# Region-routed attention, local window attention and a gated recurrence over 56x56 images

A Trainium2 kernel in Tile, and a series of changes to it. Each change is traced through the code, then its result is given.

The row loop runs over `rows`, seven window rows for each of `nb` images; `res` has 128 partitions for `TB` = 16 tokens of every image, so `nb` is 8. `region` gathers the four regions routed to each 8x8 region, keeps 32 of the 256 scores per query and adds the attention to the depthwise sum. The entries of `todo` project the previous row, run the 7-wide window attention and store residuals to `t2` and gate terms to `xg` in DRAM. `recurrence` reads those back 16 tokens at a time; each `step` puts the gate terms and the recurrent matmuls into PSUM, transposes them on VectorE and applies `Tanh` on ScalarE. Semaphores are derived from the order in which the code's accesses to each tile are traced, and `advance` traces recurrence steps between regions at higher priority.

## The inputs

The reference program's inputs, by name, type and shape:

~~~text
x: float32 [8, 56, 56, 256]
L0_conv_qkv_w: float32 [768, 256]
L0_conv_qkv_b: float32 [768]
L0_conv_lepe_w: float32 [256, 1, 3, 3]
L0_conv_lepe_b: float32 [256]
L0_conv_out_w: float32 [256, 256]
L0_conv_out_b: float32 [256]
L1_attn_Wq: float32 [256, 256]
L1_attn_bq: float32 [256]
L1_attn_Wk: float32 [256, 256]
L1_attn_bk: float32 [256]
L1_attn_Wv: float32 [256, 256]
L1_attn_bv: float32 [256]
L1_ffn_U_i: float32 [256, 256]
L1_ffn_V_i: float32 [256, 256]
L1_ffn_b_i: float32 [256]
L1_ffn_U_f: float32 [256, 256]
L1_ffn_V_f: float32 [256, 256]
L1_ffn_b_f: float32 [256]
L1_ffn_U_c: float32 [256, 256]
L1_ffn_V_c: float32 [256, 256]
L1_ffn_b_c: float32 [256]
L1_ffn_U_o: float32 [256, 256]
L1_ffn_V_o: float32 [256, 256]
L1_ffn_b_o: float32 [256]
~~~

## The kernel

This version passes the check below.

~~~python
from contextlib import ExitStack
import concourse.bass as bass
import concourse.tile as tile
from concourse import mybir
from concourse._compat import with_exitstack
from concourse.masks import make_identity
F32 = mybir.dt.float32
U32 = mybir.dt.uint32
AF = mybir.ActivationFunctionType
ALU = mybir.AluOpType
AX = mybir.AxisListType
PSUM = bass.MemoryType.PSUM
DRAM = bass.MemoryType.DRAM
SP = mybir.EngineType.SP
P = 128
C = 256
NWIN = 7
R = 8
W = NWIN * R
S = R * R
NREG = NWIN * NWIN
ROW = NWIN * S
N = NREG * S
HD = C // 8
TOPK = 4
KEYS = TOPK * S
ROUNDS = KEYS // 8 // 8
QB = 112
NQB = ROW // QB
NBLK = N // QB
HALO = 3
KB = QB + 2 * HALO
LINES = ROW + 2 * W
LEAD = QB + HALO
TB = 16
PRIORITY = 3000
GATES = 3
J = 4
UJ = C // J
GJ = GATES * UJ
SCALE = 1.0 / 16.0
REPLACED = -3.0e38
MASKED = -1.0e30
def _rsqrt(nc, out, var, eps, mhalf):
    nc.gpsimd.tensor_scalar(out, var, eps, None, ALU.add)
    nc.gpsimd.tensor_tensor(out, out, mhalf, ALU.pow)
def _halve(nc, t, views):
    for v in views:
        for g in (0, 2):
            w = v.rearrange("p (j g u) -> p j g u", g=GATES, u=UJ)[:, :, g, :]
            nc.vector.tensor_scalar(w, w, 0.5, None, ALU.mult)
@with_exitstack
def _layers(ctx: ExitStack, tc, a, out):
    x, xt, xh = a["x"], a["xt"], a["xh"]
    nc = tc.nc
    nb = x.shape[0]
    const = ctx.enter_context(tc.tile_pool(name="const", bufs=1))
    images_p = ctx.enter_context(tc.tile_pool(name="images", bufs=nb))
    rowp = ctx.enter_context(tc.tile_pool(name="row", bufs=2))
    keep = ctx.enter_context(tc.tile_pool(name="keep", bufs=2))
    one = ctx.enter_context(tc.tile_pool(name="one", bufs=1))
    work = ctx.enter_context(tc.tile_pool(name="work", bufs=3))
    two = ctx.enter_context(tc.tile_pool(name="two", bufs=2))
    small = ctx.enter_context(tc.tile_pool(name="small", bufs=6))
    image = ctx.enter_context(tc.tile_pool(name="image", bufs=1))
    rwork = ctx.enter_context(tc.tile_pool(name="r_work", bufs=3))
    dram = ctx.enter_context(tc.tile_pool(name="dram", bufs=1, space=DRAM))
    ps_sc = ctx.enter_context(tc.tile_pool(name="ps_sc", bufs=2, space=PSUM))
    ps_pt = ctx.enter_context(tc.tile_pool(name="ps_pt", bufs=1, space=PSUM))
    ps_av = ctx.enter_context(tc.tile_pool(name="ps_av", bufs=1, space=PSUM))
    ps_mm = ctx.enter_context(tc.tile_pool(name="ps_mm", bufs=2, space=PSUM))
    ps_r = ctx.enter_context(tc.tile_pool(name="ps_r", bufs=1, space=PSUM))
    def bank():
        return ps_mm.tile([P, 512], F32, name="mm")
    ident = const.tile([P, P + 32], F32, name="ident")
    nc.gpsimd.memset(ident, 0.0)
    make_identity(nc, ident[:, :P])
    mhalf = const.tile([P, NQB + 1], F32, name="mhalf")
    nc.vector.memset(mhalf, -0.5)
    grp = const.tile([P, P], F32, name="grp")
    nc.gpsimd.memset(grp, 0.125)
    for mult, base, step in ((1, 0, -8), (-1, 7, 8)):
        nc.gpsimd.affine_select(
            out=grp, in_=grp, compare_op=ALU.is_ge, fill=0.0, base=base,
            pattern=[[step, P // 8], [0, 8]], channel_multiplier=mult,
        )
    mask = const.tile([QB, 3, KB], F32, name="mask")
    nc.gpsimd.memset(mask, 0.0)
    for v in range(3):
        bounds = [(-1, 0, 1), (1, 2 * HALO, -1)]
        if v == 0:
            bounds.append((0, -HALO, 1))
        if v == 2:
            bounds.append((0, KB - HALO - 1, -1))
        for mult, base, step in bounds:
            nc.gpsimd.affine_select(
                out=mask[:, v, :], in_=mask[:, v, :], compare_op=ALU.is_ge, fill=MASKED,
                base=base, pattern=[[step, KB]], channel_multiplier=mult,
            )
    def load(name, shape, src):
        t = const.tile(shape, F32, name=name)
        nc.sync.dma_start(t, src)
        return t
    w0 = load("w0", [P, 2, 3 * C], a["w0t"].rearrange("(k p) o -> p k o", p=P))
    b0 = load("b0", [P, 6], a["b0c"])
    cw = load("cw", [P, 2, 9], a["lepe_w"].rearrange("(k p) t -> p k t", p=P))
    cb = load("cb", [P, 2], a["lepe_b"])
    wo = load("wo", [P, 2, C], a["wot"].rearrange("(k p) o -> p k o", p=P))
    w1 = load("w1", [P, 2, 3 * C], a["w1t"].rearrange("(k p) o -> p k o", p=P))
    b1 = load("b1", [P, 4], a["b1c"])
    wu = load("wu", [P, 2, GATES * C], a["ut"].rearrange("(k p) o -> p k o", p=P))
    bv0 = load("bv0", [QB, C], a["bv0"].to_broadcast((QB, C)))
    bo = load("bo", [QB, C], a["bo"].to_broadcast((QB, C)))
    bv1 = load("bv1", [KB, C], a["bv1"].to_broadcast((KB, C)))
    bu = load("bu", [QB, GATES * C], a["br"].to_broadcast((QB, GATES * C)))
    _halve(nc, wu, [wu[:, k, :] for k in range(2)])
    _halve(nc, bu, [bu])
    diag = const.tile([P, 2, 9, P], F32, name="diag")
    for k in range(2):
        for t in range(9):
            nc.vector.tensor_scalar(diag[:, k, t, :], ident[:, :P], cw[:, k, t : t + 1], None, ALU.mult)
    def norm_and_route(b, im):
        def chunk(p):
            xc = two.tile([P, 2, ROW], F32, name="xchunk")
            nc.sync.dma_start(
                xc, xt[b, :, p * ROW : (p + 1) * ROW].rearrange("(k q) s -> q k s", k=2)
            )
            return xc
        def stats(p):
            if p == 0:
                im["st"] = image.tile([P, 2, NWIN, 6], F32, name="gst")
                im["pool"] = image.tile([P, 2, NREG], F32, name="pool")
            xc = chunk(p)
            for k in range(2):
                nc.vector.bn_stats(im["st"][:, k, p, :], xc[:, k, :])
            nc.vector.tensor_reduce(
                im["pool"][:, :, p * NWIN : (p + 1) * NWIN],
                xc.rearrange("p k (n s) -> p k n s", s=S), AX.X, ALU.add,
            )
        def groups():
            st = im["st"]
            mv = image.tile([P, 2, 2], F32, name="gmv")
            for k in range(2):
                nc.vector.bn_aggr(mv[:, k, :], st[:, k].rearrange("p j s -> p (j s)"))
            im["gm"] = gm = images_p.tile([P, 2, 2], F32, name="gm")
            pm = bank()
            nc.tensor.matmul(pm[:, 0:2], grp, mv[:, :, 0], start=True, stop=True)
            nc.vector.tensor_copy(gm[:, 0, :], pm[:, 0:2])
            d = image.tile([P, 2], F32, name="gd")
            nc.vector.tensor_tensor(d, mv[:, :, 0], gm[:, 0, :], ALU.subtract)
            nc.vector.tensor_tensor(d, d, d, ALU.mult)
            nc.vector.tensor_tensor(d, d, mv[:, :, 1], ALU.add)
            pv = bank()
            nc.tensor.matmul(pv[:, 0:2], grp, d, start=True, stop=True)
            nc.vector.tensor_copy(gm[:, 1, :], pv[:, 0:2])
            im["rs"] = rs = images_p.tile([P, 2], F32, name="grs")
            _rsqrt(nc, rs, gm[:, 1, :], 1e-5, mhalf[:, 0:2])
        def route():
            pool = im["pool"]
            nc.vector.tensor_scalar(pool, pool, 1.0 / S, None, ALU.mult)
            normalize(im, pool)
            qk = image.tile([P, 4, NREG], F32, name="qkr")
            for m in range(4):
                pr = bank()
                for k in range(2):
                    nc.tensor.matmul(
                        pr[:, :NREG], w0[:, k, m * P : (m + 1) * P], pool[:, k, :],
                        start=(k == 0), stop=(k == 1),
                    )
                nc.scalar.activation(
                    qk[:, m, :], pr[:, :NREG], AF.Identity, bias=b0[:, m : m + 1]
                )
            pa = bank()
            for k in range(2):
                nc.tensor.matmul(
                    pa[:NREG, :NREG], qk[:, k, :], qk[:, 2 + k, :],
                    start=(k == 0), stop=(k == 1),
                )
            ar = image.tile([NREG, NREG], F32, name="ar")
            nc.vector.tensor_copy(ar, pa[:NREG, :NREG])
            top = image.tile([NREG, 8], F32, name="atop")
            im["idx"] = idx = images_p.tile([NREG, 8], U32, name="aidx")
            nc.vector.max(top, ar)
            nc.vector.max_index(idx, top, ar)
            im["kd"] = dram.tile([NREG, P, 2 * S], F32, name=f"kd{b}")
            im["vd"] = dram.tile([N, C], F32, name=f"vd{b}")
        def keys_values(p):
            xn = chunk(p)
            normalize(im, xn)
            ks = two.tile([P, NWIN, 2, S], F32, name="ks")
            for m in range(2):
                pk = bank()
                for k in range(2):
                    nc.tensor.matmul(
                        pk[:, :ROW], w0[:, k, C + m * P : C + (m + 1) * P],
                        xn[:, k, :], start=(k == 0), stop=(k == 1),
                    )
                nc.scalar.activation(
                    ks[:, :, m, :], pk[:, :ROW].rearrange("p (q s) -> p q s", s=S),
                    AF.Identity, bias=b0[:, 2 + m : 3 + m],
                )
            nc.sync.dma_start(
                im["kd"][p * NWIN : (p + 1) * NWIN].rearrange("q p s -> p q s"),
                ks.rearrange("p q k s -> p q (k s)"),
            )
            for i in range(NQB):
                pv = bank()
                for k in range(2):
                    nc.tensor.matmul(
                        pv[:QB, :C], xn[:, k, i * QB : (i + 1) * QB], w0[:, k, 2 * C :],
                        start=(k == 0), stop=(k == 1),
                    )
                vs = two.tile([QB, C], F32, name="vs")
                nc.scalar.copy(vs, pv[:QB, :C])
                nc.gpsimd.tensor_tensor(vs, vs, bv0, ALU.add)
                t0 = p * ROW + i * QB
                nc.sync.dma_start(im["vd"][t0 : t0 + QB], vs)
        return (
            [lambda p=p: stats(p) for p in range(NWIN)]
            + [groups, route]
            + [lambda p=p: keys_values(p) for p in range(NWIN)]
        )
    def normalize(im, t):
        for k in range(2):
            nc.vector.tensor_scalar(
                t[:, k, :], t[:, k, :], im["gm"][:, 0, k : k + 1], im["rs"][:, k : k + 1],
                ALU.subtract, ALU.mult,
            )
    def queries_and_lepe(b, p, im, row):
        def queries():
            row["xn"] = xn = one.tile([P, 2, LINES], F32, name="xn")
            nc.sync.dma_start(xn, xh[b, p].rearrange("(k q) s -> q k s", k=2))
            normalize(im, xn)
            row["q"] = q = rowp.tile([P, 2, ROW], F32, name="q")
            for m in range(2):
                pq = bank()
                for k in range(2):
                    nc.tensor.matmul(
                        pq[:, :ROW], w0[:, k, m * P : (m + 1) * P],
                        xn[:, k, :ROW], start=(k == 0), stop=(k == 1),
                    )
                nc.scalar.activation(
                    q[:, m, :], pq[:, :ROW], AF.Identity, bias=b0[:, m : m + 1]
                )
            row["v"] = v = rowp.tile([P, 2, R + 2, W + 2], F32, name="v")
            nc.gpsimd.memset(v[:, :, :, 0:1], 0.0)
            nc.gpsimd.memset(v[:, :, :, W + 1 :], 0.0)
            if p == 0:
                nc.gpsimd.memset(v[:, :, 0, 1 : W + 1], 0.0)
            if p == NWIN - 1:
                nc.gpsimd.memset(v[:, :, R + 1, 1 : W + 1], 0.0)
            row["sum"] = keep.tile([P, 2, R, W], F32, name="sum")
        def values(m):
            xn, v = row["xn"], row["v"]
            wv = w0[:, :, 2 * C + m * P : 2 * C + (m + 1) * P]
            bv = b0[:, 4 + m : 5 + m]
            pv = bank()
            for k in range(2):
                nc.tensor.matmul(
                    pv[:, :ROW], wv[:, k, :], xn[:, k, :ROW],
                    start=(k == 0), stop=(k == 1),
                )
            nc.scalar.activation(
                v[:, m, 1 : R + 1, 1 : W + 1].rearrange("p r (q s) -> p q r s", s=R),
                pv[:, :ROW].rearrange("p (q r s) -> p q r s", r=R, s=R),
                AF.Identity, bias=bv,
            )
            for near, lo, to in ((p - 1, ROW, 0), (p + 1, ROW + W, R + 1)):
                if not 0 <= near < NWIN:
                    continue
                ph = bank()
                for k in range(2):
                    nc.tensor.matmul(
                        ph[:, :W], wv[:, k, :], xn[:, k, lo : lo + W],
                        start=(k == 0), stop=(k == 1),
                    )
                nc.scalar.activation(v[:, m, to, 1 : W + 1], ph[:, :W], AF.Identity, bias=bv)
        def convolve(m):
            pl = bank()
            for t in range(9):
                nc.tensor.matmul(
                    pl[:, :ROW], diag[:, m, t, :],
                    row["v"][:, m, t // 3 : t // 3 + R, t % 3 : t % 3 + W],
                    start=(t == 0), stop=(t == 8),
                )
            nc.scalar.activation(
                row["sum"][:, m].rearrange("p r w -> p (r w)"), pl[:, :ROW], AF.Identity,
                bias=cb[:, m : m + 1],
            )
        return [
            queries,
            lambda: values(0),
            lambda: values(1),
            lambda: convolve(0),
            lambda: convolve(1),
        ]
    def region(n, qi, im, row):
        _, regs = nc.values_load_multi_w_load_instructions(
            im["idx"][n : n + 1, 0:TOPK], engines=[SP], min_val=0, max_val=NREG - 1,
            skip_runtime_bounds_check_because="max_index returns places in 49 columns",
        )
        kg = work.tile([P, TOPK, 2, S], F32, name="kg")
        vg = work.tile([P, 2, C], F32, name="vg")
        for j, reg in enumerate(regs):
            nc.sync.dma_start(
                kg[:, j].rearrange("p k s -> p (k s)"),
                im["kd"][bass.ds(reg, 1)].rearrange("o p s -> p (o s)"),
            )
            nc.sync.dma_start(
                vg[(j % 2) * S : (j % 2 + 1) * S, j // 2, :], im["vd"][bass.ds(reg * S, S), :]
            )
        av = ps_av.tile([P, 2, S], F32, name="av")
        for g in range(4):
            rows = slice(g * HD, (g + 1) * HD)
            sc = ps_sc.tile([P, KEYS], F32, name="sc")
            for k in range(2):
                nc.tensor.matmul(
                    sc[k * S : (k + 1) * S, :], row["q"][rows, k, qi * S : (qi + 1) * S],
                    kg[rows, :, k, :], start=True, stop=True,
                )
            top = small.tile([P, ROUNDS, 8], F32, name="top")
            left = work.tile([P, KEYS], F32, name="left")
            src = sc
            for r in range(ROUNDS):
                nc.vector.max(top[:, r, :], src)
                nc.vector.match_replace(left, top[:, r, :], src, REPLACED)
                src = left
            nmax = small.tile([P, 1], F32, name="nmax")
            nc.gpsimd.tensor_scalar(nmax, top[:, 0, 0:1], -SCALE, None, ALU.mult)
            pe = work.tile([P, KEYS], F32, name="pe")
            nc.scalar.activation(pe, sc, AF.Exp, bias=nmax, scale=SCALE)
            tot = small.tile([P, 1], F32, name="tot")
            nc.vector.scalar_tensor_tensor(
                pe, left, REPLACED, pe, ALU.is_equal, ALU.mult, accum_out=tot
            )
            inv = small.tile([P, 1], F32, name="inv")
            nc.vector.reciprocal(inv, tot)
            nc.scalar.activation(pe, pe, AF.Copy, scale=inv)
            pt = ps_pt.tile([P, 2, P], F32, name="pt")
            for jj in range(2):
                nc.tensor.transpose(pt[:, jj, :], pe[:, jj * P : (jj + 1) * P], ident[:, :P])
            pts = work.tile([P, 2, P], F32, name="pts")
            nc.scalar.copy(pts, pt)
            for k in range(2):
                for jj in range(2):
                    nc.tensor.matmul(
                        av[rows, k, :], vg[:, jj, k * P + g * HD : k * P + (g + 1) * HD],
                        pts[:, jj, k * S : (k + 1) * S], start=(jj == 0), stop=(jj == 1),
                    )
        def add():
            cols = slice(qi * R, (qi + 1) * R)
            nc.vector.tensor_tensor(
                row["sum"][:, :, :, cols], av.rearrange("p k (r s) -> p k r s", s=R),
                row["sum"][:, :, :, cols], ALU.add,
            )
        return add
    def layer_norm(i, src, mv, rs):
        xl = two.tile([QB, C], F32, name="xln")
        nc.vector.tensor_scalar(
            xl, src, mv[:, i, 0:1], rs[:, i : i + 1], ALU.subtract, ALU.mult
        )
        pt = bank()
        for k in range(2):
            nc.tensor.transpose(
                pt[:, k * QB : (k + 1) * QB], xl[:, k * P : (k + 1) * P], ident[:QB, :QB]
            )
        return pt[:, : 2 * QB].rearrange("p (k t) -> p k t", t=QB)
    def project(b, p, im, row):
        def begin():
            row["x1"] = x1 = keep.tile([QB, NQB, C], F32, name="x1")
            row["xc"] = keep.tile([P, 2, LEAD + ROW + HALO], F32, name="xc")
            row["st"] = small.tile([QB, NQB, 6], F32, name="st")
            row["mv"] = small.tile([QB, NQB, 2], F32, name="mv")
            nc.sync.dma_start(
                x1, x[b, p * ROW : (p + 1) * ROW, :].rearrange("(i t) c -> t i c", t=QB)
            )
            for i in range(NQB):
                nc.gpsimd.tensor_tensor(x1[:, i, :], x1[:, i, :], bo, ALU.add)
        def block(i):
            x1, st, mv = row["x1"], row["st"], row["mv"]
            po = bank()
            for k in range(2):
                nc.tensor.matmul(
                    po[:QB, :C],
                    row["sum"][:, k].rearrange("p r w -> p (r w)")[:, i * QB : (i + 1) * QB],
                    wo[:, k, :], start=(k == 0), stop=(k == 1),
                )
            nc.vector.tensor_tensor(x1[:, i, :], po[:QB, :C], x1[:, i, :], ALU.add)
            nc.vector.bn_stats(st[:, i, :], x1[:, i, :])
            nc.vector.bn_aggr(mv[:, i, :], st[:, i, :])
        def end():
            x1, xc, mv = row["x1"], row["xc"], row["mv"]
            rs = small.tile([QB, NQB], F32, name="rs")
            _rsqrt(nc, rs, mv[:, :, 1], 1e-5, mhalf[:QB, :NQB])
            for i in range(NQB):
                nc.scalar.copy(
                    xc[:, :, LEAD + i * QB : LEAD + (i + 1) * QB],
                    layer_norm(i, x1[:, i, :], mv, rs),
                )
            if p == 0:
                nc.gpsimd.memset(xc[:, :, LEAD - HALO : LEAD], 0.0)
            else:
                nc.gpsimd.tensor_copy(xc[:, :, :LEAD], im["xl"])
            if p == NWIN - 1:
                nc.gpsimd.memset(xc[:, :, LEAD + ROW :], 0.0)
            else:
                im["xl"] = images_p.tile([P, 2, LEAD], F32, name="xl")
                nc.gpsimd.tensor_copy(im["xl"], xc[:, :, ROW : ROW + LEAD])
        return [begin] + [lambda i=i: block(i) for i in range(NQB)] + [end]
    def window_attention(b, p, im, row):
        lo = 0 if p else 1
        hi = NQB + 1 if p == NWIN - 1 else NQB
        def queries_keys():
            xc = row["xc"]
            c0, c1 = lo * QB, hi * QB + 2 * HALO
            row["q1"] = q1 = one.tile([P, 2, LEAD + ROW], F32, name="q1")
            row["k1"] = k1 = one.tile([P, 2, LEAD + ROW + HALO], F32, name="k1")
            for off, t, a0, a1 in ((0, q1, c0 + HALO, c1 - HALO), (2, k1, c0, c1)):
                for m in range(2):
                    for f in range(a0, a1, 512):
                        g = min(f + 512, a1)
                        pq = bank()
                        for k in range(2):
                            nc.tensor.matmul(
                                pq[:, : g - f], w1[:, k, (off + m) * P : (off + m + 1) * P],
                                xc[:, k, f:g], start=(k == 0), stop=(k == 1),
                            )
                        nc.scalar.activation(
                            t[:, m, f:g], pq[:, : g - f], AF.Identity,
                            bias=b1[:, off + m : off + m + 1],
                        )
            row["t2"] = one.tile([QB, NQB + 1, C], F32, name="t2")
            row["st2"] = small.tile([QB, NQB + 1, 6], F32, name="st2")
            row["mv2"] = small.tile([QB, NQB + 1, 2], F32, name="mv2")
        def block(i):
            xc, to = row["xc"], row["t2"]
            x1 = row["x1"][:, i - 1, :] if i else im["x1l"]
            n = NQB * p + i - 1
            pv = bank()
            for k in range(2):
                nc.tensor.matmul(
                    pv[:KB, :C], xc[:, k, i * QB : i * QB + KB], w1[:, k, 2 * C :],
                    start=(k == 0), stop=(k == 1),
                )
            v1 = two.tile([KB, C], F32, name="v1")
            nc.scalar.copy(v1, pv[:KB, :C])
            nc.gpsimd.tensor_tensor(v1, v1, bv1, ALU.add)
            ps = bank()
            for k in range(2):
                nc.tensor.matmul(
                    ps[:QB, :KB], row["q1"][:, k, HALO + i * QB : HALO + (i + 1) * QB],
                    row["k1"][:, k, i * QB : i * QB + KB], start=(k == 0), stop=(k == 1),
                )
            s1 = two.tile([QB, KB], F32, name="s1")
            nc.vector.scalar_tensor_tensor(
                s1, ps[:QB, :KB], SCALE, mask[:, 0 if n == 0 else 2 if n == NBLK - 1 else 1, :],
                ALU.mult, ALU.add,
            )
            nmax = small.tile([QB, 1], F32, name="nmax1")
            nc.vector.tensor_reduce(nmax, s1, AX.X, ALU.max, negate=True)
            tot = small.tile([QB, 1], F32, name="tot1")
            nc.scalar.activation(s1, s1, AF.Exp, bias=nmax, accum_out=tot)
            inv = small.tile([QB, 1], F32, name="inv1")
            nc.vector.reciprocal(inv, tot)
            pt = bank()
            nc.tensor.transpose(pt[:KB, :QB], s1, ident[:QB, :QB])
            p1 = two.tile([KB, QB], F32, name="p1")
            nc.scalar.copy(p1, pt[:KB, :QB])
            po = bank()
            nc.tensor.matmul(po[:QB, :C], p1, v1, start=True, stop=True)
            nc.vector.scalar_tensor_tensor(
                to[:, i, :], po[:QB, :C], inv, x1, ALU.mult, ALU.add
            )
            nc.vector.bn_stats(row["st2"][:, i, :], to[:, i, :])
            nc.vector.bn_aggr(row["mv2"][:, i, :], row["st2"][:, i, :])
        def begin_gates():
            row["rs2"] = small.tile([QB, NQB + 1], F32, name="rs2")
            _rsqrt(
                nc, row["rs2"][:, lo:hi], row["mv2"][:, lo:hi, 1], 1e-5, mhalf[:QB, lo:hi]
            )
            for i in range(lo, hi):
                n = NQB * p + i - 1
                nc.sync.dma_start(t2[n][:, b, :], row["t2"][:, i, :])
            if p < NWIN - 1:
                im["x1l"] = images_p.tile([QB, C], F32, name="x1l")
                nc.gpsimd.tensor_copy(im["x1l"], row["x1"][:, NQB - 1, :])
        def gates(i):
            xl = two.tile([P, 2, QB], F32, name="xlT")
            nc.scalar.copy(xl, layer_norm(i, row["t2"][:, i, :], row["mv2"], row["rs2"]))
            gs = two.tile([QB, GATES * C], F32, name="gs")
            for f, g in ((0, 2 * C), (2 * C, 3 * C)):
                pg = bank()
                for k in range(2):
                    nc.tensor.matmul(
                        pg[:QB, : g - f], xl[:, k, :], wu[:, k, f:g],
                        start=(k == 0), stop=(k == 1),
                    )
                nc.scalar.copy(gs[:, f:g], pg[:QB, : g - f])
            nc.gpsimd.tensor_tensor(gs, gs, bu, ALU.add)
            nc.sync.dma_start(xg[NQB * p + i - 1][:, b, :], gs)
        return (
            [queries_keys]
            + [lambda i=i: block(i) for i in range(lo, hi)]
            + [begin_gates]
            + [lambda i=i: gates(i) for i in range(lo, hi)]
        )
    t2 = [dram.tile([QB, nb, C], F32, name=f"t2d{n}") for n in range(NBLK)]
    xg = [dram.tile([QB, nb, GATES * C], F32, name=f"xgd{n}") for n in range(NBLK)]
    V = load("r_v", [P, 2, GATES * C], a["vt"].rearrange("k p m -> p k m"))
    _halve(nc, V, [V[:, k, :] for k in range(2)])
    nc.vector.tensor_scalar(V, V, 0.5, None, ALU.mult)
    state = {
        "h": const.tile([P, 2, 1, nb], F32, name="r_h0"),
        "hc": const.tile([P, 2, nb], F32, name="r_hc0"),
    }
    for t in state.values():
        nc.vector.memset(t, 0.0)
    state["h"] = state["h"][:, :, 0, :]
    def compact(t):
        return t.rearrange("p (c x) -> p c x", x=32)[:, :, :nb]
    def recurrence(blk):
        n, lo = divmod(blk * TB, QB)
        own = {}
        def begin():
            own["gin"] = gin = rwork.tile([P, GATES * C], F32, name="r_gin", bufs=2)
            own["res"] = res = rwork.tile([P, C], F32, name="r_res", bufs=2)
            own["hs"] = rwork.tile([P, 2, TB, nb], F32, name="r_hs", bufs=2)
            nc.sync.dma_start(gin, xg[n][lo : lo + TB].rearrange("t b g -> (t b) g"))
            nc.sync.dma_start(res, t2[n][lo : lo + TB].rearrange("t b g -> (t b) g"))
        def step(t):
            gin, hs, h, hc = own["gin"], own["hs"], state["h"], state["hc"]
            pic = ps_r.tile([P, 2 * UJ], F32, name="r_pic")
            po = ps_r.tile([P, UJ], F32, name="r_po")
            parts = ((pic, 0, 2 * UJ), (po, 2 * UJ, UJ))
            for to, f, w in parts:
                for j in range(J):
                    nc.tensor.matmul(
                        to[32 * j : 32 * j + 32, :], ident[:, nb * t : nb * t + 32],
                        gin[:, j * GJ + f : j * GJ + f + w],
                        start=True, stop=False, skip_group_check=True,
                    )
            for to, f, w in parts:
                for k in range(2):
                    for j in range(J):
                        nc.tensor.matmul(
                            to[32 * j : 32 * j + nb, :], h[:, k, :],
                            V[:, k, j * GJ + f : j * GJ + f + w],
                            start=False, stop=(k == 1), skip_group_check=True,
                        )
            tic = rwork.tile([P, 2 * UJ], F32, name="r_tic")
            nc.vector.transpose(tic, pic)
            ig = rwork.tile([P, 4, nb], F32, name="r_ig")
            nc.scalar.activation(ig, compact(tic), AF.Tanh)
            to_ = rwork.tile([P, UJ], F32, name="r_to")
            nc.vector.transpose(to_, po)
            og = rwork.tile([P, 2, nb], F32, name="r_og")
            nc.scalar.activation(og, compact(to_), AF.Tanh)
            m = rwork.tile([P, 2, nb], F32, name="r_m")
            nc.vector.scalar_tensor_tensor(
                m, ig[:, 0:2, :], 1.0, ig[:, 2:4, :], ALU.add, ALU.mult
            )
            c = rwork.tile([P, 2, nb], F32, name="r_c")
            nc.vector.scalar_tensor_tensor(c, hc, 0.5, m, ALU.mult, ALU.add)
            tch = rwork.tile([P, 2, nb], F32, name="r_tc")
            nc.scalar.activation(tch, c, AF.Tanh, scale=0.5)
            hn = hs[:, :, t, :]
            nc.vector.scalar_tensor_tensor(hn, og, 1.0, tch, ALU.add, ALU.mult)
            state["h"] = hn
            state["hc"] = hc = rwork.tile([P, 2, nb], F32, name="r_hc")
            nc.gpsimd.tensor_tensor(hc, hn, c, ALU.mult)
        def end():
            hs, res = own["hs"], own["res"]
            pt = bank()[:, : 2 * P].rearrange("p (k q) -> p k q", k=2)
            r = res.rearrange("p (j k u) -> p k j u", j=J, k=2)
            for k in range(2):
                nc.tensor.transpose(
                    pt[:, k, :], hs[:, k].rearrange("p t b -> p (t b)"), ident[:, :P]
                )
            for k in range(2):
                nc.vector.scalar_tensor_tensor(
                    r[:, k], pt[:, k, :].rearrange("p (j u) -> p j u", j=J), 0.5, r[:, k],
                    ALU.mult, ALU.add,
                )
            nc.sync.dma_start(
                out[:, blk * TB : (blk + 1) * TB, :].rearrange("b t c -> t b c"), res
            )
        return [begin] + [lambda t=t: step(t) for t in range(TB)] + [end]
    rows = [(b, p) for p in range(NWIN) for b in range(nb)]
    images = [{} for _ in range(nb)]
    state_of = [{} for _ in rows]
    def after(g):
        b, p = rows[g]
        im, row = images[b], state_of[g]
        return project(b, p, im, row) + window_attention(b, p, im, row)
    steps = []
    ready = 0
    def advance(n):
        with tc.high_priority(offset=PRIORITY):
            for s in steps[:n]:
                s()
        del steps[:n]
    norm = norm_and_route(0, images[0])
    for s in norm + queries_and_lepe(0, 0, images[0], state_of[0]):
        s()
    add = None
    for g, (b, p) in enumerate(rows):
        todo = after(g - 1) if g else []
        if p == 0 and b + 1 < nb:
            todo += norm_and_route(b + 1, images[b + 1])
        if g + 1 < len(rows):
            nb_, np_ = rows[g + 1]
            todo += queries_and_lepe(nb_, np_, images[nb_], state_of[g + 1])
        if p and b == 1:
            blocks = (NQB * p - 1) * QB // TB
            for k in range(ready, blocks):
                steps += recurrence(k)
            ready = blocks
            rate = -(-len(steps) // (NWIN * nb))
        for qi in range(NWIN):
            done = region(p * NWIN + qi, qi, images[b], state_of[g])
            if add is not None:
                add()
            add = done
            n = -(-len(todo) // (NWIN - qi))
            for s in todo[:n]:
                s()
            todo = todo[n:]
            if steps:
                advance(rate)
    add()
    for s in after(len(rows) - 1):
        s()
    for k in range(ready, N // TB):
        steps += recurrence(k)
    advance(len(steps))
def _body(tc, a, out):
    _layers(tc, a, out)
def _layout(i):
    import numpy as np
    i = {k: np.asarray(v) for k, v in i.items()}
    x = i["x"]
    b = x.shape[0]
    regions = x.reshape(b, NWIN, R, NWIN, R, C).transpose(0, 5, 1, 3, 2, 4)
    u, v, bg = (
        np.stack([np.atleast_2d(i[f"L1_ffn_{n}_{g}"]) for g in "ico"], 1) for n in "UVb"
    )
    u, v, bg = (
        w.reshape(-1, GATES, J, UJ).transpose(0, 2, 1, 3).reshape(-1, GATES * C)
        for w in (u, v, bg)
    )
    v = v.reshape(J, 2, 32, GATES * C).transpose(1, 0, 2, 3).reshape(2, P, GATES * C)
    cm = x.transpose(0, 3, 1, 2)
    xh = np.zeros((b, NWIN, C, LINES), np.float32)
    xh[..., :ROW] = regions.reshape(b, C, NWIN, ROW).transpose(0, 2, 1, 3)
    for p in range(NWIN):
        if p:
            xh[:, p, :, ROW : ROW + W] = cm[:, :, p * R - 1, :]
        if p < NWIN - 1:
            xh[:, p, :, ROW + W :] = cm[:, :, (p + 1) * R, :]
    a = {
        "xt": regions.reshape(b, C, N),
        "xh": xh,
        "x": x.reshape(b, N, C),
        "w0t": i["L0_conv_qkv_w"].T,
        "b0c": i["L0_conv_qkv_b"].reshape(6, P).T,
        "bv0": i["L0_conv_qkv_b"][None, 2 * C :],
        "lepe_w": i["L0_conv_lepe_w"].reshape(C, 9),
        "lepe_b": i["L0_conv_lepe_b"].reshape(2, P).T,
        "wot": i["L0_conv_out_w"].T,
        "bo": i["L0_conv_out_b"][None],
        "w1t": np.concatenate([i["L1_attn_W" + n].T for n in "qkv"], 1),
        "b1c": np.concatenate([i["L1_attn_bq"], i["L1_attn_bk"]]).reshape(4, P).T,
        "bv1": i["L1_attn_bv"][None],
        "ut": u,
        "vt": v,
        "br": bg,
    }
    return {k: np.ascontiguousarray(v) for k, v in a.items()}
def kernel(**inputs):
    import concourse.bacc as bacc
    from concourse.bass_utils import run_bass_kernel_spmd
    arrays = _layout(inputs)
    nc = bacc.Bacc("TRN2", target_bir_lowering=False, num_devices=1)
    aps = {
        n: nc.dram_tensor(n, v.shape, mybir.dt.from_np(v.dtype), kind="ExternalInput").ap()
        for n, v in arrays.items()
    }
    out = nc.dram_tensor("out", arrays["x"].shape, F32, kind="ExternalOutput").ap()
    with tile.TileContext(nc) as tc:
        _body(tc, aps, out)
    r = run_bass_kernel_spmd(nc, [arrays], core_ids=[0])
    return r.results[0]["out"].reshape(inputs["x"].shape)
~~~

## The check

Each version is built for the chip and then run in the instruction-level simulator with its race detector on. The run must end, and the outputs must be finite and agree with the reference within bounds. A version can fail by a data race (a PSUM bank conflict among them), a semaphore race, a deadlock, NaN or inf, wrong values, a read of memory that it has not written, or a refusal by the build. The simulator fills memory that was never written with NaN and refuses most reads of bytes that still belong to an earlier tile. Tile gives a tile its slot at its first write; tiles of one tag take their slots in the order in which the code first writes them, while other ready work may be reordered; a deadlock over slots is found when the kernel is built.

## Change 1, to the kernel above

~~~diff
--- before.py
+++ after.py
@@ -33,6 +33,8 @@
 LINES = ROW + 2 * W
 LEAD = QB + HALO
 TB = 16
+XB = 8
+SLOTS = 4
 PRIORITY = 3000
 GATES = 3
 J = 4
@@ -338,7 +340,7 @@
             nc.scalar.activation(pe, pe, AF.Copy, scale=inv)
             pt = ps_pt.tile([P, 2, P], F32, name="pt")
             for jj in range(2):
-                nc.tensor.transpose(pt[:, jj, :], pe[:, jj * P : (jj + 1) * P], ident[:, :P])
+                nc.tensor.transpose(pt[:, jj, :], pe[:, jj * P : (jj + 1) * P], ident)
             pts = work.tile([P, 2, P], F32, name="pts")
             nc.scalar.copy(pts, pt)
             for k in range(2):
@@ -497,7 +499,10 @@
                     )
                 nc.scalar.copy(gs[:, f:g], pg[:QB, : g - f])
             nc.gpsimd.tensor_tensor(gs, gs, bu, ALU.add)
-            nc.sync.dma_start(xg[NQB * p + i - 1][:, b, :], gs)
+            nc.sync.dma_start(
+                xg[NQB * p + i - 1][:, b].rearrange("j t g -> t j g"),
+                gs.rearrange("t (j g) -> t j g", g=GJ),
+            )
         return (
             [queries_keys]
             + [lambda i=i: block(i) for i in range(lo, hi)]
@@ -516,30 +521,51 @@
     for t in state.values():
         nc.vector.memset(t, 0.0)
     state["h"] = state["h"][:, :, 0, :]
+    gins = [const.tile([P, XB, GJ], F32, name=f"r_gin{i}") for i in range(2)]
+    for t in gins:
+        nc.gpsimd.memset(t, 0.0)
+    pics = ps_r.tile([P, SLOTS, 2 * UJ], F32, name="r_pic")
+    pos = ps_r.tile([P, SLOTS, UJ], F32, name="r_po")
+    for t in (pics, pos):
+        t = t.rearrange("p s u -> p (s u)")
+        nc.tensor.matmul(
+            t, gins[0].rearrange("p t g -> p (t g)")[:, :P], wu[:, 0, : t.shape[1]],
+            start=True, stop=True, skip_group_check=True,
+        )
+    made = {"tokens": 0, "loaded": 0, "pic": 0, "po": 0}
+    def load_terms(end):
+        while made["loaded"] < min(end, made["tokens"]):
+            t = made["loaded"]
+            n, lo = divmod(t, QB)
+            for j in range(J):
+                nc.sync.dma_start(
+                    gins[t // XB % 2][32 * j : 32 * j + nb], xg[n][j, :, lo : lo + XB, :]
+                )
+            made["loaded"] += XB
+    def place_terms(end, name):
+        to, f, w = {"pic": (pics, 0, 2 * UJ), "po": (pos, 2 * UJ, UJ)}[name]
+        while made[name] < min(end, made["loaded"]):
+            t = made[name]
+            gin, s = gins[t // XB % 2], t % SLOTS
+            nc.scalar.copy(to[:, s : s + 2, :], gin[:, t % XB : t % XB + 2, f : f + w])
+            made[name] += 2
     def compact(t):
         return t.rearrange("p (c x) -> p c x", x=32)[:, :, :nb]
     def recurrence(blk):
         n, lo = divmod(blk * TB, QB)
         own = {}
         def begin():
-            own["gin"] = gin = rwork.tile([P, GATES * C], F32, name="r_gin", bufs=2)
             own["res"] = res = rwork.tile([P, C], F32, name="r_res", bufs=2)
             own["hs"] = rwork.tile([P, 2, TB, nb], F32, name="r_hs", bufs=2)
-            nc.sync.dma_start(gin, xg[n][lo : lo + TB].rearrange("t b g -> (t b) g"))
             nc.sync.dma_start(res, t2[n][lo : lo + TB].rearrange("t b g -> (t b) g"))
         def step(t):
-            gin, hs, h, hc = own["gin"], own["hs"], state["h"], state["hc"]
-            pic = ps_r.tile([P, 2 * UJ], F32, name="r_pic")
-            po = ps_r.tile([P, UJ], F32, name="r_po")
-            parts = ((pic, 0, 2 * UJ), (po, 2 * UJ, UJ))
-            for to, f, w in parts:
-                for j in range(J):
-                    nc.tensor.matmul(
-                        to[32 * j : 32 * j + 32, :], ident[:, nb * t : nb * t + 32],
-                        gin[:, j * GJ + f : j * GJ + f + w],
-                        start=True, stop=False, skip_group_check=True,
-                    )
-            for to, f, w in parts:
+            hs, h, hc = own["hs"], state["h"], state["hc"]
+            at = blk * TB + t
+            load_terms(at // XB * XB + 2 * XB)
+            for name in ("pic", "po"):
+                place_terms(at + 1, name)
+            pic, po = pics[:, at % SLOTS, :], pos[:, at % SLOTS, :]
+            for to, f, w in ((pic, 0, 2 * UJ), (po, 2 * UJ, UJ)):
                 for k in range(2):
                     for j in range(J):
                         nc.tensor.matmul(
@@ -555,6 +581,7 @@
             nc.vector.transpose(to_, po)
             og = rwork.tile([P, 2, nb], F32, name="r_og")
             nc.scalar.activation(og, compact(to_), AF.Tanh)
+            place_terms(at + 3, "pic")
             m = rwork.tile([P, 2, nb], F32, name="r_m")
             nc.vector.scalar_tensor_tensor(
                 m, ig[:, 0:2, :], 1.0, ig[:, 2:4, :], ALU.add, ALU.mult
@@ -563,6 +590,7 @@
             nc.vector.scalar_tensor_tensor(c, hc, 0.5, m, ALU.mult, ALU.add)
             tch = rwork.tile([P, 2, nb], F32, name="r_tc")
             nc.scalar.activation(tch, c, AF.Tanh, scale=0.5)
+            place_terms(at + 3, "po")
             hn = hs[:, :, t, :]
             nc.vector.scalar_tensor_tensor(hn, og, 1.0, tch, ALU.add, ALU.mult)
             state["h"] = hn
@@ -615,12 +643,11 @@
             for k in range(ready, blocks):
                 steps += recurrence(k)
             ready = blocks
+            made["tokens"] = (NQB * p - 1) * QB
             rate = -(-len(steps) // (NWIN * nb))
         for qi in range(NWIN):
             done = region(p * NWIN + qi, qi, images[b], state_of[g])
-            if add is not None:
-                add()
-            add = done
+            done()
             n = -(-len(todo) // (NWIN - qi))
             for s in todo[:n]:
                 s()
~~~

The change copies gate terms from `gins` into standing `pics` and `pos` slots, reshapes the `xg` store, passes all of `ident` to a transpose, and calls `done()` right after each region. Two things are to be checked: whether the allocated shapes of `ident` and `xg` fit every use, and whether `add` and `made["tokens"]` hold what the code after the row loop needs.

`ident` keeps its allocation `const.tile([P, P + 32], F32, name="ident")`, 160 columns, and `region` now passes all of it. A transpose is `in.T @ identity`, so the output has 160 columns, while `pt[:, jj, :]` has 128. `xg` also keeps `[QB, nb, GATES * C]`: `[:, b]` has two axes for a rearrange that names three, and `xg[n][j, :, lo : lo + XB, :]` puts four indices on three axes. Neither shape fits its new use.

`add = None` stands before the row loop and the diff removes `add = done`, so the `add()` after the loop calls `None`. `made["tokens"]` is last set at `p` = 6, to 23 x 112 = 2576, while the steps after the loop run to `N` = 3136. The last 560 tokens would not be loaded.

All of these except the transpose lie later. `gates` needs `g` of at least 1, the recurrence steps need `p` of at least 1, and the rest follows the loop. At `g` = 0, `qi` = 0, `region` reaches the 160-against-128 transpose, and the build refuses it.

Verdict: the build refuses it.

Result: the version was refused by the build.

~~~text
AssertionError: matmul output free dimension mismatch: expected 160 (rhs free dimension), but got 128
  line 717, in kernel: _body(tc, aps, out)
  line 664, in _body: _layers(tc, a, out)
  line 649, in _layers: done = region(p * NWIN + qi, qi, images[b], state_of[g])
  line 343, in region: nc.tensor.transpose(pt[:, jj, :], pe[:, jj * P : (jj + 1) * P], ident)
~~~

## Change 2, to the kernel above

~~~diff
--- before.py
+++ after.py
@@ -33,6 +33,8 @@
 LINES = ROW + 2 * W
 LEAD = QB + HALO
 TB = 16
+XB = 8
+SLOTS = 4
 PRIORITY = 3000
 GATES = 3
 J = 4
@@ -72,9 +74,8 @@
     ps_r = ctx.enter_context(tc.tile_pool(name="ps_r", bufs=1, space=PSUM))
     def bank():
         return ps_mm.tile([P, 512], F32, name="mm")
-    ident = const.tile([P, P + 32], F32, name="ident")
-    nc.gpsimd.memset(ident, 0.0)
-    make_identity(nc, ident[:, :P])
+    ident = const.tile([P, P], F32, name="ident")
+    make_identity(nc, ident)
     mhalf = const.tile([P, NQB + 1], F32, name="mhalf")
     nc.vector.memset(mhalf, -0.5)
     grp = const.tile([P, P], F32, name="grp")
@@ -118,7 +119,7 @@
     diag = const.tile([P, 2, 9, P], F32, name="diag")
     for k in range(2):
         for t in range(9):
-            nc.vector.tensor_scalar(diag[:, k, t, :], ident[:, :P], cw[:, k, t : t + 1], None, ALU.mult)
+            nc.vector.tensor_scalar(diag[:, k, t, :], ident, cw[:, k, t : t + 1], None, ALU.mult)
     def norm_and_route(b, im):
         def chunk(p):
             xc = two.tile([P, 2, ROW], F32, name="xchunk")
@@ -338,7 +339,7 @@
             nc.scalar.activation(pe, pe, AF.Copy, scale=inv)
             pt = ps_pt.tile([P, 2, P], F32, name="pt")
             for jj in range(2):
-                nc.tensor.transpose(pt[:, jj, :], pe[:, jj * P : (jj + 1) * P], ident[:, :P])
+                nc.tensor.transpose(pt[:, jj, :], pe[:, jj * P : (jj + 1) * P], ident)
             pts = work.tile([P, 2, P], F32, name="pts")
             nc.scalar.copy(pts, pt)
             for k in range(2):
@@ -497,7 +498,10 @@
                     )
                 nc.scalar.copy(gs[:, f:g], pg[:QB, : g - f])
             nc.gpsimd.tensor_tensor(gs, gs, bu, ALU.add)
-            nc.sync.dma_start(xg[NQB * p + i - 1][:, b, :], gs)
+            nc.sync.dma_start(
+                xg[NQB * p + i - 1][:, b].rearrange("j t g -> t j g"),
+                gs.rearrange("t (j g) -> t j g", g=GJ),
+            )
         return (
             [queries_keys]
             + [lambda i=i: block(i) for i in range(lo, hi)]
@@ -505,7 +509,7 @@
             + [lambda i=i: gates(i) for i in range(lo, hi)]
         )
     t2 = [dram.tile([QB, nb, C], F32, name=f"t2d{n}") for n in range(NBLK)]
-    xg = [dram.tile([QB, nb, GATES * C], F32, name=f"xgd{n}") for n in range(NBLK)]
+    xg = [dram.tile([J, nb, QB, GJ], F32, name=f"xgd{n}") for n in range(NBLK)]
     V = load("r_v", [P, 2, GATES * C], a["vt"].rearrange("k p m -> p k m"))
     _halve(nc, V, [V[:, k, :] for k in range(2)])
     nc.vector.tensor_scalar(V, V, 0.5, None, ALU.mult)
@@ -516,30 +520,51 @@
     for t in state.values():
         nc.vector.memset(t, 0.0)
     state["h"] = state["h"][:, :, 0, :]
+    gins = [const.tile([P, XB, GJ], F32, name=f"r_gin{i}") for i in range(2)]
+    for t in gins:
+        nc.gpsimd.memset(t, 0.0)
+    pics = ps_r.tile([P, SLOTS, 2 * UJ], F32, name="r_pic")
+    pos = ps_r.tile([P, SLOTS, UJ], F32, name="r_po")
+    for t in (pics, pos):
+        t = t.rearrange("p s u -> p (s u)")
+        nc.tensor.matmul(
+            t, gins[0].rearrange("p t g -> p (t g)")[:, :P], wu[:, 0, : t.shape[1]],
+            start=True, stop=True, skip_group_check=True,
+        )
+    made = {"tokens": 0, "loaded": 0, "pic": 0, "po": 0}
+    def load_terms(end):
+        while made["loaded"] < min(end, made["tokens"]):
+            t = made["loaded"]
+            n, lo = divmod(t, QB)
+            for j in range(J):
+                nc.sync.dma_start(
+                    gins[t // XB % 2][32 * j : 32 * j + nb], xg[n][j, :, lo : lo + XB, :]
+                )
+            made["loaded"] += XB
+    def place_terms(end, name):
+        to, f, w = {"pic": (pics, 0, 2 * UJ), "po": (pos, 2 * UJ, UJ)}[name]
+        while made[name] < min(end, made["loaded"]):
+            t = made[name]
+            gin, s = gins[t // XB % 2], t % SLOTS
+            nc.scalar.copy(to[:, s : s + 2, :], gin[:, t % XB : t % XB + 2, f : f + w])
+            made[name] += 2
     def compact(t):
         return t.rearrange("p (c x) -> p c x", x=32)[:, :, :nb]
     def recurrence(blk):
         n, lo = divmod(blk * TB, QB)
         own = {}
         def begin():
-            own["gin"] = gin = rwork.tile([P, GATES * C], F32, name="r_gin", bufs=2)
             own["res"] = res = rwork.tile([P, C], F32, name="r_res", bufs=2)
             own["hs"] = rwork.tile([P, 2, TB, nb], F32, name="r_hs", bufs=2)
-            nc.sync.dma_start(gin, xg[n][lo : lo + TB].rearrange("t b g -> (t b) g"))
             nc.sync.dma_start(res, t2[n][lo : lo + TB].rearrange("t b g -> (t b) g"))
         def step(t):
-            gin, hs, h, hc = own["gin"], own["hs"], state["h"], state["hc"]
-            pic = ps_r.tile([P, 2 * UJ], F32, name="r_pic")
-            po = ps_r.tile([P, UJ], F32, name="r_po")
-            parts = ((pic, 0, 2 * UJ), (po, 2 * UJ, UJ))
-            for to, f, w in parts:
-                for j in range(J):
-                    nc.tensor.matmul(
-                        to[32 * j : 32 * j + 32, :], ident[:, nb * t : nb * t + 32],
-                        gin[:, j * GJ + f : j * GJ + f + w],
-                        start=True, stop=False, skip_group_check=True,
-                    )
-            for to, f, w in parts:
+            hs, h, hc = own["hs"], state["h"], state["hc"]
+            at = blk * TB + t
+            load_terms(at // XB * XB + 2 * XB)
+            for name in ("pic", "po"):
+                place_terms(at + 1, name)
+            pic, po = pics[:, at % SLOTS, :], pos[:, at % SLOTS, :]
+            for to, f, w in ((pic, 0, 2 * UJ), (po, 2 * UJ, UJ)):
                 for k in range(2):
                     for j in range(J):
                         nc.tensor.matmul(
@@ -547,6 +572,7 @@
                             V[:, k, j * GJ + f : j * GJ + f + w],
                             start=False, stop=(k == 1), skip_group_check=True,
                         )
+            place_terms(at + 3, "pic")
             tic = rwork.tile([P, 2 * UJ], F32, name="r_tic")
             nc.vector.transpose(tic, pic)
             ig = rwork.tile([P, 4, nb], F32, name="r_ig")
@@ -563,6 +589,7 @@
             nc.vector.scalar_tensor_tensor(c, hc, 0.5, m, ALU.mult, ALU.add)
             tch = rwork.tile([P, 2, nb], F32, name="r_tc")
             nc.scalar.activation(tch, c, AF.Tanh, scale=0.5)
+            place_terms(at + 3, "po")
             hn = hs[:, :, t, :]
             nc.vector.scalar_tensor_tensor(hn, og, 1.0, tch, ALU.add, ALU.mult)
             state["h"] = hn
@@ -574,7 +601,7 @@
             r = res.rearrange("p (j k u) -> p k j u", j=J, k=2)
             for k in range(2):
                 nc.tensor.transpose(
-                    pt[:, k, :], hs[:, k].rearrange("p t b -> p (t b)"), ident[:, :P]
+                    pt[:, k, :], hs[:, k].rearrange("p t b -> p (t b)"), ident
                 )
             for k in range(2):
                 nc.vector.scalar_tensor_tensor(
~~~

The change narrows `ident`, lays `xg` out by gate group, and replaces the identity matmuls with `load_terms` and `place_terms`, which bring gate terms through `gins` into slots of `pics` and `pos`. Two things are to be checked: whether `made["tokens"]` lets `load_terms` fetch each token before its step, and whether `place_terms(at + 3, ...)` writes only slots whose earlier terms have been read.

`made = {"tokens": 0, "loaded": 0, "pic": 0, "po": 0}` gives `tokens` its value, and its only other use is the bound in `while made["loaded"] < min(end, made["tokens"])`. That test is 0 < 0 in each of the 3136 steps. No DMA fills `gins`, and `made["loaded"]` stays 0.

`place_terms` loops while `made[name] < min(end, made["loaded"])`, again 0 < 0. The calls with `at + 3` therefore make no trip and overwrite no slot. Nothing is lost there, but no gate term reaches PSUM either.

What remains is zeros. `gins` is cleared by `nc.gpsimd.memset(t, 0.0)`, so the one matmul over each of `pics` and `pos` writes 0. `h` and `hc` start at 0, and `V` times 0 adds 0. Then `ig` and `og` are `Tanh` of 0, `m` = (0 + 1) x 0, `c` = 0, `tch` = 0 and `hn` = 0, which feeds the next step. `hs` is 0 throughout, so `end` writes `res` unchanged: finite, with the whole recurrence missing.

Verdict: it gives wrong values.

Result: the version gave wrong values.

~~~text
output 0 (8, 56, 56, 256): relative error 1.019e-01 (under 2e-2 is asked for); farthest at (3, 39, 54, 96): 0.15964819490909576 for 0.806284487247467
~~~

## Change 3, to the kernel above

~~~diff
--- before.py
+++ after.py
@@ -33,6 +33,8 @@
 LINES = ROW + 2 * W
 LEAD = QB + HALO
 TB = 16
+XB = 8
+SLOTS = 4
 PRIORITY = 3000
 GATES = 3
 J = 4
@@ -72,9 +74,8 @@
     ps_r = ctx.enter_context(tc.tile_pool(name="ps_r", bufs=1, space=PSUM))
     def bank():
         return ps_mm.tile([P, 512], F32, name="mm")
-    ident = const.tile([P, P + 32], F32, name="ident")
-    nc.gpsimd.memset(ident, 0.0)
-    make_identity(nc, ident[:, :P])
+    ident = const.tile([P, P], F32, name="ident")
+    make_identity(nc, ident)
     mhalf = const.tile([P, NQB + 1], F32, name="mhalf")
     nc.vector.memset(mhalf, -0.5)
     grp = const.tile([P, P], F32, name="grp")
@@ -118,7 +119,7 @@
     diag = const.tile([P, 2, 9, P], F32, name="diag")
     for k in range(2):
         for t in range(9):
-            nc.vector.tensor_scalar(diag[:, k, t, :], ident[:, :P], cw[:, k, t : t + 1], None, ALU.mult)
+            nc.vector.tensor_scalar(diag[:, k, t, :], ident, cw[:, k, t : t + 1], None, ALU.mult)
     def norm_and_route(b, im):
         def chunk(p):
             xc = two.tile([P, 2, ROW], F32, name="xchunk")
@@ -338,7 +339,7 @@
             nc.scalar.activation(pe, pe, AF.Copy, scale=inv)
             pt = ps_pt.tile([P, 2, P], F32, name="pt")
             for jj in range(2):
-                nc.tensor.transpose(pt[:, jj, :], pe[:, jj * P : (jj + 1) * P], ident[:, :P])
+                nc.tensor.transpose(pt[:, jj, :], pe[:, jj * P : (jj + 1) * P], ident)
             pts = work.tile([P, 2, P], F32, name="pts")
             nc.scalar.copy(pts, pt)
             for k in range(2):
@@ -497,7 +498,10 @@
                     )
                 nc.scalar.copy(gs[:, f:g], pg[:QB, : g - f])
             nc.gpsimd.tensor_tensor(gs, gs, bu, ALU.add)
-            nc.sync.dma_start(xg[NQB * p + i - 1][:, b, :], gs)
+            nc.sync.dma_start(
+                xg[NQB * p + i - 1][:, b].rearrange("j t g -> t j g"),
+                gs.rearrange("t (j g) -> t j g", g=GJ),
+            )
         return (
             [queries_keys]
             + [lambda i=i: block(i) for i in range(lo, hi)]
@@ -505,7 +509,7 @@
             + [lambda i=i: gates(i) for i in range(lo, hi)]
         )
     t2 = [dram.tile([QB, nb, C], F32, name=f"t2d{n}") for n in range(NBLK)]
-    xg = [dram.tile([QB, nb, GATES * C], F32, name=f"xgd{n}") for n in range(NBLK)]
+    xg = [dram.tile([J, nb, QB, GJ], F32, name=f"xgd{n}") for n in range(NBLK)]
     V = load("r_v", [P, 2, GATES * C], a["vt"].rearrange("k p m -> p k m"))
     _halve(nc, V, [V[:, k, :] for k in range(2)])
     nc.vector.tensor_scalar(V, V, 0.5, None, ALU.mult)
@@ -516,30 +520,51 @@
     for t in state.values():
         nc.vector.memset(t, 0.0)
     state["h"] = state["h"][:, :, 0, :]
+    gins = [const.tile([P, XB, GJ], F32, name=f"r_gin{i}") for i in range(2)]
+    for t in gins:
+        nc.gpsimd.memset(t, 0.0)
+    pics = ps_r.tile([P, SLOTS, 2 * UJ], F32, name="r_pic")
+    pos = ps_r.tile([P, SLOTS, UJ], F32, name="r_po")
+    for t in (pics, pos):
+        t = t.rearrange("p s u -> p (s u)")
+        nc.tensor.matmul(
+            t, gins[0].rearrange("p t g -> p (t g)")[:, :P], wu[:, 0, : t.shape[1]],
+            start=True, stop=True, skip_group_check=True,
+        )
+    made = {"tokens": 0, "loaded": 0, "pic": 0, "po": 0}
+    def load_terms(end):
+        while made["loaded"] < min(end, made["tokens"]):
+            t = made["loaded"]
+            n, lo = divmod(t, QB)
+            for j in range(J):
+                nc.sync.dma_start(
+                    gins[t // XB % 2][32 * j : 32 * j + nb], xg[n][j, :, lo : lo + XB, :]
+                )
+            made["loaded"] += XB
+    def place_terms(end, name):
+        to, f, w = {"pic": (pics, 0, 2 * UJ), "po": (pos, 2 * UJ, UJ)}[name]
+        while made[name] < min(end, made["loaded"]):
+            t = made[name]
+            gin, s = gins[t // XB % 2], t % SLOTS
+            nc.scalar.copy(to[:, s : s + 2, :], gin[:, t % XB : t % XB + 2, f : f + w])
+            made[name] += 2
     def compact(t):
         return t.rearrange("p (c x) -> p c x", x=32)[:, :, :nb]
     def recurrence(blk):
         n, lo = divmod(blk * TB, QB)
         own = {}
         def begin():
-            own["gin"] = gin = rwork.tile([P, GATES * C], F32, name="r_gin", bufs=2)
             own["res"] = res = rwork.tile([P, C], F32, name="r_res", bufs=2)
             own["hs"] = rwork.tile([P, 2, TB, nb], F32, name="r_hs", bufs=2)
-            nc.sync.dma_start(gin, xg[n][lo : lo + TB].rearrange("t b g -> (t b) g"))
             nc.sync.dma_start(res, t2[n][lo : lo + TB].rearrange("t b g -> (t b) g"))
         def step(t):
-            gin, hs, h, hc = own["gin"], own["hs"], state["h"], state["hc"]
-            pic = ps_r.tile([P, 2 * UJ], F32, name="r_pic")
-            po = ps_r.tile([P, UJ], F32, name="r_po")
-            parts = ((pic, 0, 2 * UJ), (po, 2 * UJ, UJ))
-            for to, f, w in parts:
-                for j in range(J):
-                    nc.tensor.matmul(
-                        to[32 * j : 32 * j + 32, :], ident[:, nb * t : nb * t + 32],
-                        gin[:, j * GJ + f : j * GJ + f + w],
-                        start=True, stop=False, skip_group_check=True,
-                    )
-            for to, f, w in parts:
+            hs, h, hc = own["hs"], state["h"], state["hc"]
+            at = blk * TB + t
+            load_terms(at // XB * XB + 2 * XB)
+            for name in ("pic", "po"):
+                place_terms(at + 1, name)
+            pic, po = pics[:, at % SLOTS, :], pos[:, at % SLOTS, :]
+            for to, f, w in ((pic, 0, 2 * UJ), (po, 2 * UJ, UJ)):
                 for k in range(2):
                     for j in range(J):
                         nc.tensor.matmul(
@@ -574,7 +599,7 @@
             r = res.rearrange("p (j k u) -> p k j u", j=J, k=2)
             for k in range(2):
                 nc.tensor.transpose(
-                    pt[:, k, :], hs[:, k].rearrange("p t b -> p (t b)"), ident[:, :P]
+                    pt[:, k, :], hs[:, k].rearrange("p t b -> p (t b)"), ident
                 )
             for k in range(2):
                 nc.vector.scalar_tensor_tensor(
@@ -615,6 +640,7 @@
             for k in range(ready, blocks):
                 steps += recurrence(k)
             ready = blocks
+            made["tokens"] = (NQB * p - 1) * QB
             rate = -(-len(steps) // (NWIN * nb))
         for qi in range(NWIN):
             done = region(p * NWIN + qi, qi, images[b], state_of[g])
@@ -630,6 +656,7 @@
     add()
     for s in after(len(rows) - 1):
         s()
+    made["tokens"] = N
     for k in range(ready, N // TB):
         steps += recurrence(k)
     advance(len(steps))
~~~

The change narrows `ident`, lays `xg` out by gate group, and has `load_terms` and `place_terms` bring gate terms through `gins` into `pics` and `pos`, onto which the recurrent matmuls accumulate. Two things are to be checked: whether the written-bits of `pics` and `pos` make every `start=False` matmul add to the copied terms, and whether `load_terms` refills a `gins` buffer only after its tokens are placed.

`pics` and `pos` each take one matmul with `start=True` before any step, over 128 partitions and 512 or 256 columns. The Trainium skill, "PSUM — Partial Sum Buffer", says such a matmul sets the written-bits of its outputs, that ScalarE writes leave the bits alone, and that a matmul without the flag adds where a bit is set. The two tiles have a bank each, and the step matmuls use `start=False`. So every one adds to what `nc.scalar.copy` placed. The copy covers all 128 partitions; those past `nb` in each quadrant hold zeros from the memset.

`load_terms(at // XB * XB + 2 * XB)` loads the current group of 8 and the next. Group G + 2 takes group G's buffer no earlier than step 8(G + 1); G's last pair was placed at step 8G + 6, so the DMA is traced after that read and waits for it.

The cap `made["tokens"]`, (4p - 1) x 112, equals 16 x `blocks` and is a multiple of 8. Every listed step therefore finds its tokens loaded, after all eight images' `gates` stores.

Verdict: it passes the check.

Result: the version passed the check.

## Change 4, on top of change 3

~~~diff
--- before.py
+++ after.py
@@ -531,23 +531,15 @@
             t, gins[0].rearrange("p t g -> p (t g)")[:, :P], wu[:, 0, : t.shape[1]],
             start=True, stop=True, skip_group_check=True,
         )
-    made = {"tokens": 0, "loaded": 0, "pic": 0, "po": 0}
-    def load_terms(end):
-        while made["loaded"] < min(end, made["tokens"]):
-            t = made["loaded"]
-            n, lo = divmod(t, QB)
-            for j in range(J):
-                nc.sync.dma_start(
-                    gins[t // XB % 2][32 * j : 32 * j + nb], xg[n][j, :, lo : lo + XB, :]
-                )
-            made["loaded"] += XB
-    def place_terms(end, name):
-        to, f, w = {"pic": (pics, 0, 2 * UJ), "po": (pos, 2 * UJ, UJ)}[name]
-        while made[name] < min(end, made["loaded"]):
-            t = made[name]
-            gin, s = gins[t // XB % 2], t % SLOTS
-            nc.scalar.copy(to[:, s : s + 2, :], gin[:, t % XB : t % XB + 2, f : f + w])
-            made[name] += 2
+    def load_terms(t):
+        n, lo = divmod(t, QB)
+        for j in range(J):
+            nc.sync.dma_start(
+                gins[t // XB % 2][32 * j : 32 * j + nb], xg[n][j, :, lo : lo + XB, :]
+            )
+    def place_terms(t, to, f, w):
+        gin, s = gins[t // XB % 2], t % SLOTS
+        nc.scalar.copy(to[:, s : s + 2, :], gin[:, t % XB : t % XB + 2, f : f + w])
     def compact(t):
         return t.rearrange("p (c x) -> p c x", x=32)[:, :, :nb]
     def recurrence(blk):
@@ -560,9 +552,8 @@
         def step(t):
             hs, h, hc = own["hs"], state["h"], state["hc"]
             at = blk * TB + t
-            load_terms(at // XB * XB + 2 * XB)
-            for name in ("pic", "po"):
-                place_terms(at + 1, name)
+            if at % XB == 0 and at + XB < N:
+                load_terms(at + XB)
             pic, po = pics[:, at % SLOTS, :], pos[:, at % SLOTS, :]
             for to, f, w in ((pic, 0, 2 * UJ), (po, 2 * UJ, UJ)):
                 for k in range(2):
@@ -572,6 +563,9 @@
                             V[:, k, j * GJ + f : j * GJ + f + w],
                             start=False, stop=(k == 1), skip_group_check=True,
                         )
+            ahead = at % 2 == 0 and at + 2 < N
+            if ahead:
+                place_terms(at + 2, pics, 0, 2 * UJ)
             tic = rwork.tile([P, 2 * UJ], F32, name="r_tic")
             nc.vector.transpose(tic, pic)
             ig = rwork.tile([P, 4, nb], F32, name="r_ig")
@@ -588,6 +582,8 @@
             nc.vector.scalar_tensor_tensor(c, hc, 0.5, m, ALU.mult, ALU.add)
             tch = rwork.tile([P, 2, nb], F32, name="r_tc")
             nc.scalar.activation(tch, c, AF.Tanh, scale=0.5)
+            if ahead:
+                place_terms(at + 2, pos, 2 * UJ, UJ)
             hn = hs[:, :, t, :]
             nc.vector.scalar_tensor_tensor(hn, og, 1.0, tch, ALU.add, ALU.mult)
             state["h"] = hn
@@ -637,10 +633,13 @@
             todo += queries_and_lepe(nb_, np_, images[nb_], state_of[g + 1])
         if p and b == 1:
             blocks = (NQB * p - 1) * QB // TB
+            if not ready:
+                load_terms(0)
+                place_terms(0, pics, 0, 2 * UJ)
+                place_terms(0, pos, 2 * UJ, UJ)
             for k in range(ready, blocks):
                 steps += recurrence(k)
             ready = blocks
-            made["tokens"] = (NQB * p - 1) * QB
             rate = -(-len(steps) // (NWIN * nb))
         for qi in range(NWIN):
             done = region(p * NWIN + qi, qi, images[b], state_of[g])
@@ -656,7 +655,6 @@
     add()
     for s in after(len(rows) - 1):
         s()
-    made["tokens"] = N
     for k in range(ready, N // TB):
         steps += recurrence(k)
     advance(len(steps))
~~~

The change drops the `made` counters: an initial load and placement prime the pipeline, after which every eighth step loads tokens from `at + XB` and every second step places the pair at `at + 2`, by fixed rules. Two things are to be checked: whether every `load_terms(at + XB)` follows the `gates` stores of the `xg` tokens it reads, and whether each `place_terms` call finds its `gins` tokens loaded and its slots already read.

At `p` = 1, `b` = 1, `blocks` is 3 x 112 / 16 = 21, which gives 21 x 18 = 378 entries in `steps` and a `rate` of 7. The step with `at` = 328 is entry 20 x 18 + 9 = 369, traced by the 53rd `advance`. At seven calls a row, that is row `p` = 2, `b` = 0, `qi` = 3.

In that row `todo` has 21 entries, three per `qi`, traced ahead of `advance`. Entries 0 to 5 are `project`, 6 is `queries_keys`, 7 to 10 are blocks, 11 is `begin_gates` and 12 is `gates(0)` for image 7. At `qi` = 3 only entries 0 to 11 are done. The step calls `load_terms(336)`, and `divmod(336, 112)` is (3, 0). It reads tokens 0 to 7 of `xg[3]` for all eight images, but image 7's store comes at `qi` = 4. No earlier write exists to wait for, so that eighth of the read is unwritten memory, NaN.

`place_terms(at + 2, ...)` is in order: its slots held `at - 2` and `at - 1`, already transposed, and its group's load was issued earlier.

Verdict: it produces NaN or inf.

Result: the version produced NaN or inf.

~~~text
NonfiniteError: xgd3_219 has 1536 nan elements, 12.5%
~~~

## Change 5, on top of change 3

~~~diff
--- before.py
+++ after.py
@@ -572,6 +572,7 @@
                             V[:, k, j * GJ + f : j * GJ + f + w],
                             start=False, stop=(k == 1), skip_group_check=True,
                         )
+            place_terms(at + 3, "pic")
             tic = rwork.tile([P, 2 * UJ], F32, name="r_tic")
             nc.vector.transpose(tic, pic)
             ig = rwork.tile([P, 4, nb], F32, name="r_ig")
@@ -588,6 +589,7 @@
             nc.vector.scalar_tensor_tensor(c, hc, 0.5, m, ALU.mult, ALU.add)
             tch = rwork.tile([P, 2, nb], F32, name="r_tc")
             nc.scalar.activation(tch, c, AF.Tanh, scale=0.5)
+            place_terms(at + 3, "po")
             hn = hs[:, :, t, :]
             nc.vector.scalar_tensor_tensor(hn, og, 1.0, tch, ALU.add, ALU.mult)
             state["h"] = hn
@@ -599,7 +601,7 @@
             r = res.rearrange("p (j k u) -> p k j u", j=J, k=2)
             for k in range(2):
                 nc.tensor.transpose(
-                    pt[:, k, :], hs[:, k].rearrange("p t b -> p (t b)"), ident
+                    pt[:, k, :], hs[:, k].rearrange("p t b -> p (t b)"), ident[:, :P]
                 )
             for k in range(2):
                 nc.vector.scalar_tensor_tensor(
~~~

The change adds two `place_terms(at + 3, ...)` calls to `step`, one after the recurrent matmuls and one after the last `Tanh`, and slices `ident` to `[:, :P]` in `end`. Two things are to be checked: whether the slots of `pics` and `pos` written ahead belong to steps whose transposes have read them, and whether the `gins` tokens copied ahead are loaded and not yet replaced.

At even `at`, `place_terms(at + 1, name)` leaves `made[name]` at `at + 2` or finds it there. The new call then copies the pair `at + 2`, `at + 3` if it is loaded; at odd `at` the counter has reached `at + 3` or `made["loaded"]` and it makes no trip. With `SLOTS` = 4 that pair's slots last held `at - 2` and `at - 1`. Their `nc.vector.transpose(tic, pic)` and `nc.vector.transpose(to_, po)` stand in the two preceding steps, so the copy waits for those reads. Step `at` itself uses the other pair. The Trainium skill, "PSUM — Partial Sum Buffer", says ScalarE writes leave the written-bits alone, so the later `start=False` matmuls add.

`load_terms` at the top of the step loads through the next group of 8, capped at `made["tokens"]`. The test against `made["loaded"]` keeps any token beyond the cap from being copied; its own step places it later. Group G's last pair, 8G + 6, is copied at step 8G + 4, while its buffer is refilled no earlier than step 8G + 8.

`ident` has `P` columns, so `ident[:, :P]` is the same operand.

Verdict: it passes the check.

Result: the version passed the check.
